# A change to a kernel

A Trainium2 kernel in raw Bass. Each change is traced through the code before it is run; then its result is given, and at the end why.

## The inputs

From the reference program:

~~~python
kernel_name = 'mk_adj_preln_d4_adj_r2_88bc3b'
~~~

The reference program's inputs, by name, type and shape:

~~~text
x: float32 [1354, 512]
adj: float32 [1354, 1354]
L1_gnn_adj_scaling_factor: float32 []
L1_gnn_weight: float32 [512, 512]
L1_gnn_wgt_alpha: float32 []
L1_gnn_act_alpha: float32 []
L1_gnn_act_alpha2: float32 []
L2_gnn_W1: float32 [512, 64]
L2_gnn_W2: float32 [64, 64]
L2_gnn_W3: float32 [512, 64]
L2_gnn_U1_0: float32 [512, 512]
L2_gnn_U1_1: float32 [512, 512]
L2_gnn_U2_0: float32 [512, 512]
L2_gnn_U2_1: float32 [512, 512]
L2_gnn_gamma: float32 [512]
L2_gnn_beta: float32 [512]
L3_gnn_W: float32 [8, 512, 64]
L3_gnn_a1: float32 [8, 64]
L3_gnn_a2: float32 [8, 64]
L3_gnn_W1: float32 [256, 512]
L3_gnn_b1: float32 [256]
L3_gnn_W2: float32 [128, 256]
L3_gnn_b2: float32 [128]
L3_gnn_W3: float32 [256, 128]
L3_gnn_b3: float32 [256]
L3_gnn_W4: float32 [512, 256]
L3_gnn_b4: float32 [512]
~~~

## The kernel

This version passes the check below. Parts that the changes do not touch are left out, as marked.

~~~python
import concourse.bass as bass
from concourse import mybir
F32 = mybir.dt.float32
BF16 = mybir.dt.bfloat16
ALU = mybir.AluOpType
ACT = mybir.ActivationFunctionType
AX_X = mybir.AxisListType.X
N, D, P = 1354, 512, 128
NT = -(-N // P)
NP = NT * P
DC = D // P
HEADS, HD, ATTN = 8, 64, 64
CHUNKS = [(0, 512), (512, 1024), (1024, N)]
MAGIC = 1.5 * 2.0 ** 23
ACT_LEVELS = 15.0
WGT_LEVELS = 7.0
LEAD_ROWS = ((range(0, 2), range(9, NT)),) * 2
OWN_ROWS = range(2, 9)
FIRST_PICK = 16
# ... lines 20 to 31 stand in the diff
        sup_done sup_a sup_b sup_c q_ready q_staged logits nmax exp_done pt_turned pt_copied
        att_done ln_stats ln_affine ln_tile pads_ready h3_ready h3_turned h3_copied g0_done g1_done qk_done
        g0_kept g1_kept xa_ready xa_turned xa_copied xu_done xu_kept g2_done qk2_done qk2_kept
        search_e search_s own_mid ctl lead_mid verdict lead_moved tally act_sum rk_ready g2_kept
        z_added qk_kept u_in x_spilled pick0 pick1 pick2 pick3 keep_ready gam_in beta_in x_beta
        x3_ready x_back h4_ready h4_turned h4_copied wh_done wh_kept wa_done wa_kept scores_done scores_kept mask_sign
        ed_turned ed_row wcat_in mask_done rows_out db0_in db1_in dmax_step dmax_kept ab_ready
        ab_turned ab_rows ab_out ab0_in ab1_in wh_staged low_ready t_ready t_own p_exp t_masked
        t_masked_own p_used h0_ready h1_ready head_kept sums_out sums_in inverses inv_in ev_b ev_c ev_exp enc_ready mlp_in
        o1_done o1_kept o2_done o2_kept o3_done o3_kept y4_done out_a out_ready out_stored
    """.split()
    S = {n: nc.alloc_semaphore(n) for n in sem_names}
    stage = {i: nc.alloc_semaphore(f"stage{i}_ended") for i in (10,)}
    WORDS = 53208
    arena = nc.alloc_sbuf_tensor("arena", [P, WORDS], F32)
# ... lines 47 to 53 left out
    def nodes(off):
        return view(off, NT * D).rearrange("p (t d) -> p t d", d=D)
    oF = [region(NT * D) for _ in range(4)]
    F = [nodes(o) for o in oF]
# ... lines 58 to 62 left out
    U = view(oU, 2 * DC * D).rearrange("p (u c d) -> p u c d", u=2, c=DC)
# ... lines 64 to 69 left out
    oXA = region(2 * D)
    XA = [view(oXA + b * D, D) for b in range(2)]
    oHT = region(2 * D)
    HT = [view(oHT + b * D, D) for b in range(2)]
# ... lines 74 to 76 left out
    scratch1 = view(oHT + D, N // 2).bitcast(BF16)
# ... lines 78 to 85 left out
    (deg, dinv, rsum, rinv, lna, lnb, rad, root, nmax, Zs, tau, lo, hi, Fm, mid, ge, kept, rk) = cols
# ... lines 87 to 93 left out
    bound, signs, base = deg, rsum, rad
    def bank(i, w=512):
        return ps[:, i * 512:i * 512 + w]
    wq = view(oF[3], 1024).bitcast(BF16).rearrange("p (c d) -> p c d", d=D)
# ... lines 98 to 103 left out
    w1t = view(oF[1], D)[0:ATTN, :]
    w2 = view(oF[1] + D, ATTN)[0:ATTN, :]
    stats = view(oQS, 6 * NT).rearrange("p (t s) -> p t s", s=6)
    lt = [view(oQS + 80 + i * NT, NT) for i in range(4)]
    A_PARTS = [[view(oE + (3 * i + b) * NP // 2, NP // 2).bitcast(BF16) for b in range(3)] for i in range(3)]
    a_left = view(oE + 9 * NP // 2, NP)
    q16 = view(oE + 11 * NP // 2, NT * D // 2).bitcast(BF16).rearrange("p (t d) -> p t d", d=D)
    mean_var = view(oQS + 80, 2 * NT).rearrange("p (t j) -> p t j", j=2)
# ... lines 112 to 118 left out
    gamma_b = view(oU + 2048, D)
    beta_b = view(oHT, D)
    Wa = view(oU + 2560, DC * 16).rearrange("p (c j) -> p c j", j=16)
    mask_raw = [QKT, view(oU + 2624, NP)]
    WT = view(oF[2], DC * D).rearrange("p (q d) -> p q d", d=D)
    a_heads = view(oF[2] + DC * D, 4 * DC).rearrange("p (q s u) -> p q s u", s=2, u=2)
    Wcat = view(oU, 2048).rearrange("p (c d) -> p c d", d=D)
# ... lines 126 to 161 left out
    def tiles(body, after_two=None):
        def run(e):
            body(0, 0, 0)
            body(1, 1, 0)
            if after_two:
                after_two()
            with e.Fori(1, NT // 2) as p:
                body(2 * p, 0, p)
                body(2 * p + 1, 1, p)
            body(NT - 1, 0, NT // 2)
# ... lines 172 to 186 left out
    def col(c, t):
        return c[:, bass.ds(t, 1)]
# ... lines 189 to 205 left out
    MOVES = TRIALS - PAIR
    block = nc.Block()
    with block:
        @block.sync
        def _(e):
            def at_block(t, b):
                e.dma_start(ST[b], ins["adjT_blocks"][bass.ds(t, 1), :, :].rearrange("o p n -> (o p) n")).then_inc(S[f"at{b}_in"], 16)
            def split_block(t):
                if t >= 2:
                    e.wait_ge(S["a_rest"], t - 1)
                e.dma_start(PT[t % 2], ins["adjT_blocks"][t:t + 1, :, :].rearrange("o p n -> (o p) n")).then_inc(S[f"row{t % 2}_in"], 16)
            def load_at_blocks(used, first=0):
                for t in range(first, NT):
                    two_back(e, S[used], t)
                    at_block(t, t % 2)
# ... lines 221 to 235 stand in the diff
            e.wait_ge(S["rsum_done"], NT)
            for t in range(NT):
                two_back(e, S["p1_product"], t)
                at_block(t, t % 2)
                if t == 1:
                    split_block(0)
                    split_block(1)
                if t in BLOCKS_AT:
                    split_block(2 + BLOCKS_AT.index(t))
            e.wait_ge(S["q_a"], 1)
            e.dma_start(U[:, 0], ins["L2_gnn_U1_0"].rearrange("(c p) d -> p c d", p=P)).then_inc(S["u_in"], 16)
            e.dma_start(U[:, 1], ins["L2_gnn_U1_1"].rearrange("(c p) d -> p c d", p=P)).then_inc(S["u_in"], 16)
            e.wait_ge(S["p1_product"], NT)
            at_block(0, 0)
# ... lines 250 to 257 left out
            e.dma_start(U[:, 0], ins["L2_gnn_U2_0"].rearrange("(c p) d -> p c d", p=P)).then_inc(S["u_in"], 16)
            e.dma_start(U[:, 1], ins["L2_gnn_U2_1"].rearrange("(c p) d -> p c d", p=P)).then_inc(S["u_in"], 16)
# ... lines 260 to 263 left out
            e.dma_start(gamma_b, ins["gamma_b"]).then_inc(S["gam_in"], 16)
            e.dma_start(F[1], spill.rearrange("(t p) d -> p t d", p=P)).then_inc(S["x_back"], 16)
            e.wait_ge(S["p4_product"], NT)
            e.dma_start(WT, ins["WT"].rearrange("p (q d) -> p q d", d=D)).then_inc(S["wcat_in"], 16)
            e.dma_start(a_heads, ins["a_heads"].rearrange("p (q s u) -> p q s u", s=2, u=2)).then_inc(S["wcat_in"], 16)
            e.dma_start(Wcat, ins["Wcat"].rearrange("(c p) m -> p c m", p=P)).then_inc(S["wcat_in"], 16)
            for t in range(NT):
                two_back(e, S["mask_sign"], t)
                e.dma_start(mask_raw[t % 2], ins["adj_rows"][t * P:(t + 1) * P, :]).then_inc(S[f"row{t % 2}_in"], 16)
            e.wait_ge(S["pt_turned"], 2 * NT)
            def load_mask_t(t):
                if t >= 2:
                    e.wait_ge(S["mask_sign"], NT + t - 1)
                e.dma_start(PT[t % 2], ins["adjT_rows"][t * P:(t + 1) * P, :]).then_inc(S[f"row{t % 2}_in"], 16)
# ... lines 278 to 282 left out
            for b in range(2):
                e.dma_start(DB[b], rows_dram[b:b + 1, 0:N].to_broadcast([P, N])).then_inc(S[f"db{b}_in"], 16)
            for h in range(2, HEADS):
# ... lines 286 to 288 left out
                e.dma_start(DB[h % 2], rows_dram[h:h + 1, 0:N].to_broadcast([P, N])).then_inc(S[f"db{h % 2}_in"], 16)
# ... lines 290 to 292 left out
            def load_ab(h, b):
                for i in range(2):
                    e.dma_start(AB[b][i], rows_dram[bass.ds(h + 8 + 8 * i, 1), 0:N].to_broadcast([P, N])).then_inc(S[f"ab{b}_in"], 16)
# ... lines 296 to 319 left out
            e.dma_start(m1, ins["M1"].rearrange("(c p) m -> p c m", p=P)).then_inc(S["mlp_in"], 16)
            e.dma_start(m2, ins["M2"].rearrange("(c p) m -> p c m", p=P)).then_inc(S["mlp_in"], 16)
            e.dma_start(m3, ins["M3"]).then_inc(S["mlp_in"], 16)
            e.dma_start(m4, ins["M4"].rearrange("(c p) m -> p c m", p=P)).then_inc(S["mlp_in"], 16)
            e.dma_start(b4b, ins["b4_b"]).then_inc(S["mlp_in"], 16)
            e.dma_start(bcols[:, 0:5], ins["bcols"]).then_inc(S["mlp_in"], 16)
# ... lines 326 to 333 left out
        def _(e):
            e.memset(ident, 0.0).then_inc(S["const_id0"], 1)
            e.memset(identb, 0.0).then_inc(S["const_id0"], 1)
            e.memset(ones, 1.0).then_inc(S["const_id0"], 1)
            e.memset(far, FAR).then_inc(S["const_id0"], 1)
            e.wait_ge(S["const_id0"], 3)
            e.affine_select(out=ident, in_=ident, compare_op=ALU.not_equal, fill=1.0, base=0,
                            pattern=[[-1, P]], channel_multiplier=1).then_inc(S["const_ready"], 1)
            e.affine_select(out=identb, in_=identb, compare_op=ALU.not_equal, fill=1.0, base=0,
                            pattern=[[-1, P]], channel_multiplier=1).then_inc(S["const_ready"], 1)
            e.wait_ge(S["beta_in"], 16)
            for t in range(NT):
                e.wait_ge(S["h3_ready"], t + 1)
                e.tensor_tensor(out=F[0][:, t, :], in0=F[0][:, t, :], in1=beta_b, op=ALU.add).then_inc(S["x_beta"], 1)
            e.wait_ge(S["ln_tile"], 2 * NT)
# ... lines 349 to 356 left out
            for s in range(2):
                e.wait_ge(S["exp_done"], NT * (s + 1))
                for g, rows in enumerate(LEAD_ROWS[s]):
# ... lines 360 to 363 left out
                    for j in range(TRIALS):
# ... lines 365 to 367 left out
                        step(e.tensor_scalar(ge[:, c], signs[:, c], float(N), mid[:, c], ALU.add, ALU.mult))
                        e.tensor_scalar(Fm[:, c], ge[:, c], 0.5, tau[:, c], ALU.mult, ALU.add).then_inc(S["tally"], 1)
            end_stage(e, 10)
            e.memset(encT[:, :, N:NP], 0.0)
            e.memset(QKT[:, N:NP], 1.0).then_inc(S["pads_ready"], 1)
            for h in range(HEADS):
                for i, k in enumerate(BY_POOL):
                    e.wait_ge(S["t_ready"], h * len(BY_POOL) + (i + 1))
                    e.tensor_tensor(out=TP[k % 4], in0=TP[k % 4], in1=maskT[:, k, 0:N], op=ALU.add).then_inc(S["t_masked"], 1)
        @block.scalar
        def _(e):
            roots = [0]
            def root_of(width_, first=0):
                roots[0] += 1
                e.wait_ge(S["sqrt_in"], roots[0])
# ... lines 383 to 403 stand in the diff
                two_back(e, S["sup_done"], t)
                e.activation(XIT[t % 2], bank(2 + t % 2, 256).bitcast(BF16), ACT.Copy).then_inc(S["xi_copied"], 1)
            def split_high(t):
                e.wait_ge(S[f"row{t % 2}_in"], ROWS_IN[t % 2] + 16 * (t // 2 + 1))
                if t >= 3:
                    e.wait_ge(S["p2_product"], t - 2)
                e.activation(A_PARTS[0][t % 3], PT[t % 2], ACT.Copy).then_inc(S["a_high"], 1)
            def split_mid(t):
                e.wait_ge(S["a_rest"], t + 1)
                e.activation(A_PARTS[1][t % 3], a_left, ACT.Copy).then_inc(S["a_mid"], 1)
            def relu_of(t, done):
                e.activation(F[1][:, t, :], F[0][:, t, :], ACT.Relu, scale=col(lna, t), bias=col(lnb, t)).then_inc(S[done], 1)
            for t in range(NT):
                if t:
                    copy_xi(t - 1)
                root_of(1, t)
                if t in SPLIT_AT:
                    split_high(SPLIT_AT.index(t))
                e.wait_ge(S["ln_tile"], t + 1)
# ... lines 423 to 432 left out
            for t in range(NT):
                if t + 3 < NT:
                    split_high(t + 3)
                root_of(1, t)
                if t + 3 < NT:
                    split_mid(t + 3)
                e.wait_ge(S["ln_tile"], NT + t + 1)
# ... lines 440 to 451 left out
            def softmax(s):
                def body(t, b, p):
                    if not isinstance(t, int) or t < NT - 1:
                        stage_q(s, t + 1, 1 - b)
                    e.wait_ge(S["nmax"], NT * s + t + 1)
                    e.activation(E[:, t, :], ps[:, b * 1536:b * 1536 + N], ACT.Exp, bias=col(nmax, t), accum_out=col(Zs, t)).then_inc(S["exp_done"], 1)
                return body
            def above(s, g, j):
# ... lines 460 to 467 left out
                e.activation(ACT_SCRATCH[0], E[:, t, :], ACT.Sign, bias=mid[:, t:t + 1],
                             accum_out=signs[:, t:t + 1]).then_inc(S["act_sum"], 1)
            def excess(s, g, j):
# ... lines 471 to 474 left out
                e.activation(ACT_SCRATCH[1], E[:, t, :], ACT.Relu, bias=mid[:, t:t + 1],
                             accum_out=bound[:, t:t + 1]).then_inc(S["act_sum"], 1)
            def judge(s, g, j):
# ... lines 478 to 481 left out
                e.activation(ge[:, t:t + 1], bound[:, t:t + 1], ACT.Sign, scale=-1.0, bias=Fm[:, t:t + 1]).then_inc(S["verdict"], 1)
            def move(s, g, j):
                t = LEAD_ROWS[s][g][j % PAIR]
                e.wait_ge(S["verdict"], TRIALS * (2 * s + g) + j + 1)
                e.activation(mid[:, t:t + 1], ge[:, t:t + 1], ACT.Identity, scale=width(j // PAIR + 1),
                             bias=mid[:, t:t + 1]).then_inc(S["lead_moved"], 1)
# ... lines 488 to 505 left out
            def scaled(t):
# ... lines 507 to 510 left out
                e.activation(XA[t % 2], bank(6 + t % 2), ACT.Identity, scale=rk[:, t:t + 1]).then_inc(S["xa_ready"], 1)
# ... lines 512 to 573 left out
            def mask_signs(t):
                e.wait_ge(S[f"row{t % 2}_in"], ROWS_AGAIN[t % 2] + 16 * (t // 2 + 1))
                e.wait_ge(S["keep_ready"], NT + (704 * (t + 1) - 1) // N + 1)
                e.activation(mneg[:, t, :], mask_raw[t % 2], ACT.Sign).then_inc(S["mask_sign"], 1)
            def mask_far(t):
                e.wait_ge(S["mask_sign"], t + 1)
                e.activation(mneg[:, t, :], mneg[:, t, :], ACT.Identity, scale=-FAR, bias=far).then_inc(S["mask_done"], 1)
            def mask_t_signs(t):
                e.wait_ge(S[f"row{t % 2}_in"], ROWS_LAST[t % 2] + 16 * (t // 2 + 1))
                e.wait_ge(S["keep_ready"], 2 * NT)
                e.activation(maskT[:, t, :], PT[t % 2], ACT.Sign).then_inc(S["mask_sign"], 1)
            def mask_t_far(t):
                e.wait_ge(S["mask_sign"], NT + t + 1)
                e.activation(maskT[:, t, :], maskT[:, t, :], ACT.Identity, scale=-FAR, bias=far).then_inc(S["mask_done"], 1)
            def masks(first, last):
                mask_signs(first)
                for t in range(first + 1, last):
                    mask_signs(t)
# ... lines 592 to 598 stand in the diff
                e.wait_ge(S["h4_turned"], t + 1)
                e.activation(F[1][:, t, :], bank(t % 2), ACT.Copy).then_inc(S["h4_copied"], 1)
            def keep_scores(first, last):
                e.wait_ge(S["scores_done"], last)
                e.activation(both[:, first:last, :].rearrange("p t j -> p (t j)"), score_cols(first, last), ACT.Copy).then_inc(S["scores_kept"], 1)
            def keep_wh(t):
                e.wait_ge(S["wh_done"], t + 1)
                e.activation(Wh[:, t, :], bank(t % 2), ACT.Copy).then_inc(S["wh_kept"], 1)
            masks(0, 4)
            turned(1, 6)
            root_of(4, 0)
            masks(4, 7)
            turned(1, 7)
            masks(7, 10)
            turned(1, 8)
            root_of(4, 0)
            root_of(3, 4)
# ... lines 616 to 622 left out
            root_of(3, 4)
            root_of(2, 7)
            h4(1, 4, 7)
            root_of(2, 7)
            root_of(1, 9)
# ... lines 628 to 631 left out
            root_of(1, 9)
            keep_h4(7)
            root_of(1, 10)
            h4(3, 9, 10)
            keep_h4(8)
            root_of(1, 10)
# ... lines 638 to 655 left out
            def head(h):
# ... lines 657 to 660 left out
                for k in range(NT):
# ... lines 662 to 666 left out
                    e.activation(PP[k % 4], TP[k % 4], ACT.Exp, bias=ed2[:, k, h:h + 1]).then_inc(S["p_exp"], 1)
# ... lines 668 to 688 left out
            for m in range(2):
                e.wait_ge(S["o1_done"], m + 1)
                e.activation(o1T[:, m, :], ps[:, m * 1536:m * 1536 + NP], ACT.Relu, bias=bcols[:, m:m + 1]).then_inc(S["o1_kept"], 1)
            e.wait_ge(S["o2_done"], 1)
            e.activation(o2T, ps[:, 0:NP], ACT.Relu, bias=bcols[:, 2:3]).then_inc(S["o2_kept"], 1)
            for m in range(2):
                e.wait_ge(S["o3_done"], m + 1)
                off = (1 - m) * 1536
                e.activation(o3T[:, m, :], ps[:, off:off + NP], ACT.Relu, bias=bcols[:, 3 + m:4 + m]).then_inc(S["o3_kept"], 1)
        @block.vector
        def _(e):
            chain = [0]
            roots = [0]
            def link(ins_):
                chain[0] += 1
                ins_.then_inc(S["link"], 1)
                e.wait_ge(S["link"], chain[0])
            def ts(out_, in_, s1, s2, op0, op1=None):
                if op1 is None:
                    return e.tensor_scalar(out_, in_, s1, None, op0)
                return e.tensor_scalar(out_, in_, s1, s2, op0, op1)
            def inverse_root(w, dst, first=0):
                r, q = root[:, first:first + w], rad[:, first:first + w]
                roots[0] += 1
                e.wait_ge(S["sqrt_out"], roots[0])
                link(e.reciprocal(dst, r))
                link(e.tensor_tensor(out=dst, in0=dst, in1=q, op=ALU.mult))
                link(e.tensor_tensor(out=dst, in0=dst, in1=r, op=ALU.add))
                link(ts(dst, dst, 0.5, None, ALU.mult))
                link(e.reciprocal(dst, dst))
            def layer_norm_stats(src):
# ... lines 720 to 736 stand in the diff
                link(ts(w_cen, w_raw, small[:, 1:2], None, ALU.subtract))
                e.scalar_tensor_tensor(out=w_raw, in0=w_cen, scalar=1.0, in1=w_cen, op0=ALU.mult, op1=ALU.mult,
                                       accum_out=small[:, 2:3]).then_inc(S["wsq_ready"], 1)
            def weight_levels():
                e.wait_ge(S["wtot2_done"], 1)
                ts(rad[:, 0:1], bank(4, 1), 1.0 / (D * D - 1), None, ALU.mult).then_inc(S["sqrt_in"], 1)
                inverse_root(1, small[:, 3:4])
                e.wait_ge(S["scal_in"], 16)
                link(e.reciprocal(small[:, 4:8], scal[:, 0:4]))
                link(ts(w_cen, w_cen, small[:, 3:4], small[:, 5:6], ALU.mult, ALU.mult))
                link(ts(w_cen, w_cen, -1.0, 1.0, ALU.max, ALU.min))
                link(ts(w_cen, w_cen, WGT_LEVELS, MAGIC, ALU.mult, ALU.add))
                link(ts(wq.rearrange("p c d -> p (c d)"), w_cen, MAGIC, None, ALU.subtract))
                link(e.tensor_tensor(out=small[:, 8:9], in0=scal[:, 1:2], in1=scal[:, 2:3], op=ALU.mult))
                link(ts(small[:, 8:9], small[:, 8:9], 1.0 / (ACT_LEVELS * WGT_LEVELS), None, ALU.mult))
# ... lines 752 to 761 stand in the diff
                e.scalar_tensor_tensor(out=Smat[:, t, :], in0=ST[b], scalar=0.0, in1=PT[b], op0=ALU.add, op1=ALU.add,
                                       accum_out=col(deg, t)).then_inc(S["deg_done"], 1)
            def start_root(t):
                e.wait_ge(S["deg_done"], t + 1)
                link(ts(col(deg, t), col(deg, t), 0.5, 1.0, ALU.mult, ALU.add))
                e.tensor_scalar(col(rad, t), col(deg, t), 1e-30, None, ALU.max).then_inc(S["sqrt_in"], 1)
            def scale_h(t):
                inverse_root(1, col(dinv, t), t)
                link(e.scalar_tensor_tensor(out=col(dinv, t), in0=col(deg, t), scalar=0.0, in1=col(dinv, t), op0=ALU.is_gt, op1=ALU.mult))
# ... lines 771 to 779 stand in the diff
            link(ts(rinv, rsum, 1.0, 1e-12, ALU.add, ALU.max))
            link(e.reciprocal(rinv, rinv))
            e.wait_ge(S["w_in"], 16)
            e.tensor_reduce(out=small[:, 0:1], in_=w_raw, op=ALU.add, axis=AX_X).then_inc(S["wsum_ready"], 1)
            for t in range(NT):
                b = t % 2
                e.wait_ge(S["l0_product"], t + 1)
                if t >= 2:
                    e.wait_ge(S["l0_scaled"], t - 1)
                e.scalar_tensor_tensor(out=XA[b], in0=bank(t % 8), scalar=0.5, in1=F[1][:, t, :], op0=ALU.mult, op1=ALU.add).then_inc(S["l0_half"], 1)
                e.wait_ge(S["l0_half"], NT + t + 1)
                ts(F[2][:, t, :], XA[b], col(dinv, t), None, ALU.mult).then_inc(S["l0_scaled"], 1)
                if t == EARLY - 1:
# ... lines 793 to 809 stand in the diff
                    e.wait_ge(S["a_low"], t)
                e.tensor_tensor(out=a_left, in0=PT[t % 2], in1=A_PARTS[0][t % 3], op=ALU.subtract).then_inc(S["a_rest"], 1)
            def split_low(t):
                e.wait_ge(S["a_mid"], t + 1)
                if t >= 3:
                    e.wait_ge(S["p2_product"], t - 2)
                e.tensor_tensor(out=A_PARTS[2][t % 3], in0=a_left, in1=A_PARTS[1][t % 3], op=ALU.subtract).then_inc(S["a_low"], 1)
            def quantise_input(t):
                b = t % 2
                e.wait_ge(S["h1_ready"], t + 1)
                two_back(e, S["q_ready"], t)
                ts(QT[b], F[1][:, t, :], small[:, 6:7], 1.0, ALU.mult, ALU.min).then_inc(S["q_a"], 1)
                e.wait_ge(S["q_a"], t + 1)
                ts(SQ[b], QT[b], ACT_LEVELS, MAGIC, ALU.mult, ALU.add).then_inc(S["q_b"], 1)
                e.wait_ge(S["q_b"], t + 1)
                two_back(e, S["xi_turned"], t)
                ts(XI[b], SQ[b], MAGIC, None, ALU.subtract).then_inc(S["xi_ready"], 1)
            def quantise_support(t):
                b = t % 2
                e.wait_ge(S["sup_done"], t + 1)
                ts(QT[b], bank(4 + b), small[:, 8:9], 0.0, ALU.mult, ALU.max).then_inc(S["sup_a"], 1)
                e.wait_ge(S["sup_a"], t + 1)
                ts(SQ[b], QT[b], small[:, 7:8], 1.0, ALU.mult, ALU.min).then_inc(S["sup_b"], 1)
                e.wait_ge(S["sup_b"], t + 1)
                ts(QT[b], SQ[b], ACT_LEVELS, MAGIC, ALU.mult, ALU.add).then_inc(S["sup_c"], 1)
                e.wait_ge(S["sup_c"], t + 1)
                ts(q16[:, t, :], QT[b], MAGIC, None, ALU.subtract).then_inc(S["q_ready"], 1)
            for t in range(NT):
                e.wait_ge(S["p1_product"], t + 1)
                e.tensor_tensor(out=F[0][:, t, :], in0=bank(t % 2), in1=F[0][:, t, :], op=ALU.add).then_inc(S["p1_added"], 1)
                e.wait_ge(S["p1_added"], t + 1)
# ... lines 841 to 847 stand in the diff
                if t in SPLIT_AT:
                    split_low(SPLIT_AT.index(t))
            quantise_support(NT - 2)
            quantise_support(NT - 1)
            for t in range(NT):
                e.wait_ge(S["p2_product"], t + 1)
                e.scalar_tensor_tensor(out=F[0][:, t, :], in0=bank(6 + t % 2), scalar=small[:, 9:10], in1=F[0][:, t, :],
                                       op0=ALU.mult, op1=ALU.add).then_inc(S["p2_added"], 1)
                e.wait_ge(S["p2_added"], t + 1)
# ... lines 857 to 863 stand in the diff
                def body(t, b, p):
                    e.wait_ge(S["logits"], NT * s + t + 1)
                    e.tensor_reduce(out=col(nmax, t), in_=ps[:, b * 1536:b * 1536 + N], op=ALU.max, axis=AX_X, negate=True).then_inc(S["nmax"], 1)
                return body
            passes, mids = [0], [0]
            def halve(rows, r):
                own, cs, before = len(rows), slice(rows[0], rows[-1] + 1), passes[0]
                for j, t in enumerate(rows):
                    if passes[0] >= 2:
                        e.wait_ge(S["search_e"], passes[0] - 1)
                    e.scalar_tensor_tensor(out=OWN_SCRATCH[passes[0] % 2], in0=E[:, t, :], scalar=mid[:, t:t + 1], in1=E[:, t, :],
                                           op0=ALU.is_gt, op1=ALU.mult, accum_out=Fm[:, t:t + 1]).then_inc(S["search_e"], 1)
                    passes[0] += 1
                    if j == 0:
                        ts(base[:, cs], mid[:, cs], width(r + 1), None, ALU.subtract).then_inc(S["search_s"], 1)
# ... lines 879 to 882 left out
                e.scalar_tensor_tensor(out=mid[:, cs], in0=ge[:, cs], scalar=width(r), in1=base[:, cs],
                                       op0=ALU.mult, op1=ALU.add).then_inc(S["own_mid"], 1)
                e.wait_ge(S["own_mid"], mids[0])
            def begin_own(rows):
                cs = slice(rows[0], rows[-1] + 1)
                link(ts(tau[:, cs], Zs[:, cs], P_TOP, None, ALU.mult))
                link(e.memset(mid[:, cs], 0.5))
            def end_own(rows):
                cs = slice(rows[0], rows[-1] + 1)
                link(e.tensor_copy(lo[:, cs], mid[:, cs]))
                link(ts(hi[:, cs], mid[:, cs], 2.0 ** -ROUNDS, None, ALU.add))
            def end_lead(s, g):
                cs = slice(LEAD_ROWS[s][g][0], LEAD_ROWS[s][g][-1] + 1)
                e.wait_ge(S["verdict"], TRIALS * (2 * s + g + 1))
                link(ts(lo[:, cs], ge[:, cs], 0.0, 2.0 ** -ROUNDS, ALU.is_lt, ALU.mult))
                link(e.tensor_tensor(out=hi[:, cs], in0=lo[:, cs], in1=mid[:, cs], op=ALU.subtract))
                link(ts(lo[:, cs], hi[:, cs], 2.0 ** -ROUNDS, None, ALU.subtract))
            def add_p3(t):
                e.wait_ge(S["p3_product"], t + 1)
                e.wait_ge(S["g0_kept"], t + 1)
                e.scalar_tensor_tensor(out=F[2][:, t, :], in0=bank(6 + t % 2), scalar=rinv[:, t:t + 1], in1=F[2][:, t, :],
                                       op0=ALU.mult, op1=ALU.add).then_inc(S["p3_added"], 1)
            def add_p4(t):
                e.wait_ge(S["p4_product"], t + 1)
                e.wait_ge(S["xu_kept"], t + 1)
                e.scalar_tensor_tensor(out=F[0][:, t, :], in0=bank(6 + t % 2), scalar=rinv[:, t:t + 1], in1=F[0][:, t, :],
                                       op0=ALU.mult, op1=ALU.add).then_inc(S["p4_added"], 1)
            def add_attention(t):
                e.wait_ge(S["att_done"], NT + t + 1)
                e.wait_ge(S["rk_ready"], NT + t + 1)
                e.scalar_tensor_tensor(out=F[0][:, t, :], in0=bank(6 + t % 2), scalar=rk[:, t:t + 1], in1=F[0][:, t, :],
                                       op0=ALU.mult, op1=ALU.add).then_inc(S["z_added"], 1)
                e.wait_ge(S["z_added"], t + 1)
                layer_norm_stats(F[0])(t, t % 2, 0)
            def mark(ins_):
                chain[0] += 1
                ins_.then_inc(S["link"], 1)
            def variances(first, last):
                for t in range(first, last):
                    mark(e.bn_aggr(out=mean_var[:, t, :], in_=stats[:, t, :]))
                e.wait_ge(S["link"], chain[0])
                ts(rad[:, first:last], mean_var[:, first:last, 1], 0.25, 0.25 * EPS, ALU.mult, ALU.add).then_inc(S["sqrt_in"], 1)
            def inverse_deviations(first, last):
                r, q, dst = root[:, first:last], rad[:, first:last], lna[:, first:last]
                roots[0] += 1
                e.wait_ge(S["sqrt_out"], roots[0])
                link(e.reciprocal(dst, r))
                link(e.tensor_tensor(out=dst, in0=dst, in1=q, op=ALU.mult))
# ... lines 931 to 937 stand in the diff
                e.wait_ge(S["gam_in"], 16)
                for t in range(first, last):
                    mark(e.scalar_tensor_tensor(out=F[0][:, t, :], in0=F[0][:, t, :], scalar=mean_var[:, t, 0:1], in1=gamma_b,
                                                op0=ALU.subtract, op1=ALU.mult))
                e.wait_ge(S["link"], chain[0])
                e.wait_ge(S["x_back"], 16)
                for t in range(first, last):
                    e.scalar_tensor_tensor(out=F[0][:, t, :], in0=F[0][:, t, :], scalar=col(lna, t), in1=F[1][:, t, :],
                                           op0=ALU.mult, op1=ALU.add).then_inc(S["x3_ready"], 1)
            def x3_begin(first, last):
                e.wait_ge(S["x3_ready"], last)
                for t in range(first, last):
                    mark(e.bn_stats(out=stats[:, t, :], in_=F[0][:, t, :]))
                e.wait_ge(S["link"], chain[0])
                variances(first, last)
            def x3_end(first, last):
                inverse_deviations(first, last)
                e.scalar_tensor_tensor(out=lnb[:, first:last], in0=mean_var[:, first:last, 0], scalar=-1.0, in1=lna[:, first:last],
                                       op0=ALU.mult, op1=ALU.mult).then_inc(S["ln_affine"], 1)
            def select(s, t, b, in_bracket):
# ... lines 958 to 961 left out
                e.scalar_tensor_tensor(out=Pt, in0=Et, scalar=col(hi, t), in1=Et, op0=ALU.is_gt, op1=ALU.mult,
                                       accum_out=col(Fm, t)).then_inc(S["pick0"], 1)
                e.wait_ge(S["pick0"], n + 1)
                e.tensor_tensor(out=Rem[b], in0=col(tau, t), in1=col(Fm, t), op=ALU.subtract).then_inc(S["pick1"], 1)
                e.scalar_tensor_tensor(out=Et, in0=Et, scalar=col(lo, t), in1=Et, op0=in_bracket, op1=ALU.mult).then_inc(S["pick1"], 1)
                e.wait_ge(S["pick1"], 2 * n + 2)
                e.tensor_tensor_scan(sc[:, 1:N + 1], Et, Pt, 0.0, ALU.add, ALU.subtract).then_inc(S["pick2"], 1)
# ... lines 969 to 971 left out
                e.scalar_tensor_tensor(out=Pt, in0=Pt, scalar=1.0, in1=Et, op0=ALU.mult, op1=ALU.max,
                                       accum_out=col(kept, t)).then_inc(S["keep_ready"], 1)
                e.wait_ge(S["keep_ready"], n + 1)
                e.reciprocal(col(rk, t), col(kept, t)).then_inc(S["rk_ready"], 1)
# ... lines 976 to 1033 left out
            def dmax(b, h):
                for t in range(NT):
# ... lines 1036 to 1039 left out
                    e.tensor_tensor_reduce(out=junk[t % len(junk)], in0=DB[b], in1=mneg[:, t, 0:N], scale=1.0, scalar=4 * FAR,
                                           op0=ALU.add, op1=ALU.max, accum_out=Dst[b][:, t:t + 1]).then_inc(S["dmax_step"], 1)
# ... lines 1042 to 1044 left out
            for h in range(HEADS):
                e.wait_ge(S[f"db{h % 2}_in"], 16 * (h // 2 + 1))
# ... lines 1047 to 1052 left out
            link(e.tensor_tensor(out=c1, in0=Dm, in1=es, op=ALU.add))
            link(e.scalar_tensor_tensor(out=c2, in0=c1, scalar=ALPHA, in1=c1, op0=ALU.mult, op1=ALU.max))
            link(e.tensor_tensor(out=abc[:, :, 0:8], in0=es, in1=c2, op=ALU.subtract))
            link(e.scalar_tensor_tensor(out=abc[:, :, 8:16], in0=es, scalar=ALPHA, in1=c2, op0=ALU.mult, op1=ALU.subtract))
            link(ts(ed8, ed, 1.0 - ALPHA, None, ALU.mult))
            ts(ed2, ed, ALPHA, None, ALU.mult).then_inc(S["ab_ready"], 1)
# ... lines 1059 to 1062 left out
            def invert(pair):
                e.wait_ge(S["sums_in"], 16 * (pair + 1))
                e.reciprocal(by_node, by_node).then_inc(S["inverses"], 1)
# ... lines 1066 to 1069 left out
            def divide_last(pair):
                e.wait_ge(S["head_kept"], 12 * (pair + 1))
                e.reciprocal(sums, sums).then_inc(S["inverses"], 1)
# ... lines 1073 to 1075 left out
            def clip(pair):
# ... lines 1077 to 1079 left out
                ts(neg, heads2, 0.0, None, ALU.min).then_inc(S["ev_c"], 1)
            def elu(pair):
                e.wait_ge(S["ev_exp"], pair + 1)
                dst = encT[:, pair, 0:N]
                e.scalar_tensor_tensor(out=dst, in0=neg, scalar=-1.0, in1=heads2, op0=ALU.add, op1=ALU.max).then_inc(S["enc_ready"], 1)
            def head(h):
                b = h % 2
                e.wait_ge(S[f"ab{b}_in"], 32 * (h // 2 + 1))
# ... lines 1088 to 1091 left out
                for k in range(NT):
                    ring_free(e, S["p_exp"], h, k)
                    e.scalar_tensor_tensor(out=TP[k % 4], in0=AB[b][0], scalar=ed8[:, k, h:h + 1], in1=low,
                                           op0=ALU.add, op1=ALU.max).then_inc(S["t_own" if k in BY_VECTOR else "t_ready"], 1)
                    if k - 1 in BY_VECTOR:
# ... lines 1097 to 1099 left out
                        e.tensor_tensor(out=T, in0=T, in1=maskT[:, k - 1, 0:N], op=ALU.add).then_inc(S["t_masked_own"], 1)
# ... lines 1101 to 1108 left out
            def finish(t, b, p):
                e.wait_ge(S["y4_done"], t + 1)
                two_back(e, S["out_ready"], t)
                e.tensor_tensor(out=XA[b], in0=bank(6 + b), in1=b4b, op=ALU.add).then_inc(S["out_a"], 1)
                e.wait_ge(S["out_a"], t + 1)
                e.tensor_tensor(out=F[0][:, t, :], in0=XA[b], in1=F[0][:, t, :], op=ALU.add).then_inc(S["out_ready"], 1)
            tiles(finish)(e)
        @block.tensor
        def _(e):
            def product(acc, lhs, rhs, last_open=False):
                for k in range(NT):
                    last = e.matmul(acc, lhs[:, k, :], rhs[:, k, :], start=(k == 0), stop=(k == NT - 1 and not last_open))
                return last
            def adjacency_product(name, rhs, base_bank, loads_before, free, with_self):
                def body(t, b, p):
                    e.wait_ge(S[f"at{b}_in"], 16 * (loads_before[b] + p + 1))
                    two_back(e, S[free], t)
                    last = product(bank(base_bank + b), STk[b], rhs, with_self)
                    if with_self:
                        last = e.matmul(bank(base_bank + b), ident, rhs[:, t, :], start=False, stop=True)
                    last.then_inc(S[f"{name}_product"], 1)
                return body
            e.wait_ge(S["const_id0"], 3)
            e.wait_ge(S["const_ready"], 2)
            e.wait_ge(S["attn_w_in"], 48)
# ... lines 1134 to 1146 stand in the diff
                    e.wait_ge(S["l0_half"], NT + 4)
                    e.matmul(bank(3, 1), ones, small[:, 0:1], start=True, stop=True).then_inc(S["wtot_done"], 1)
                if t == EARLY + 1:
                    e.wait_ge(S["wsq_ready"], 1)
                    e.wait_ge(S["l0_half"], NT + 5)
                    e.matmul(bank(4, 1), ones, small[:, 2:3], start=True, stop=True).then_inc(S["wtot2_done"], 1)
            for t in range(EARLY, NT):
                if t >= 8:
                    e.wait_ge(S["l0_half"], NT + t - 7)
                for k in range(NT):
                    last = e.matmul(bank(t % 8), Smat[:, k, t * P:(t + 1) * P], F[1][:, k, :], start=(k == 0), stop=(k == NT - 1))
                last.then_inc(S["l0_product"], 1)
                sum_weights(t)
            e.wait_ge(S["l0_scaled"], NT)
            def turn_xi(t):
# ... lines 1162 to 1231 left out
            def logits(s):
                def body(t, b, p):
                    e.wait_ge(S["q_staged"], NT * s + t + 1)
                    two_back(e, S["exp_done"], t, NT * s)
                    for a, z in CHUNKS:
                        last = e.matmul(ps[:, b * 1536 + a:b * 1536 + z], QS[b], QKT[:, a:z], start=True, stop=True)
                    last.then_inc(S["logits"], 1)
                return body
# ... lines 1240 to 1408 left out
def kernel(**inputs):
# ... lines 1410 to 1423 left out
    arrays = {
# ... lines 1425 to 1434 left out
        "gamma_b": broad(g["L2_gnn_gamma"]), "beta_b": broad(g["L2_gnn_beta"]),
        "Wcat": np.ascontiguousarray(g["L3_gnn_W"].transpose(1, 0, 2)).reshape(D, HEADS * HD),
        "WT": np.ascontiguousarray(g["L3_gnn_W"].reshape(4, 2, D, HD).transpose(1, 3, 0, 2)).reshape(P, 4 * D),
# ... lines 1438 to 1445 left out
    ins = {n: nc.dram_tensor(n, a.shape, mb.dt.from_np(a.dtype), kind="ExternalInput").ap() for n, a in arrays.items()}
    out = nc.dram_tensor("out", [N, D], F32, kind="ExternalOutput").ap()
    spill = nc.dram_tensor("x_spill", [NP, D], F32, kind="Internal").ap()
    rows = nc.dram_tensor("score_rows", [24, NP], F32, kind="Internal").ap()
    build(nc, ins, out, spill, rows)
    r = run(nc, [arrays], core_ids=[0])
    return r.results[0]["out"]
~~~

## The check

Each version is built for the chip and then run in the instruction-level simulator with its race detector on. The run must end, and the outputs must be finite and agree with the reference within bounds. A version can fail by a data race, a semaphore race, a deadlock, NaN or inf, wrong values, a read of memory that it has not written, or a refusal by the build. The simulator fills memory that was never written with NaN and refuses most reads of bytes that still belong to an earlier tile.

## Change 1, to the kernel above

~~~diff
--- before.py
+++ after.py
@@ -20,12 +20,13 @@
 ROUNDS = 24
 P_TOP = 0.9
 EPS = 1e-5
-EARLY = 7
+EARLY = 8
+X_PARTS = {0: 1, 1: 3, 3: NT}
 FAR = -1.0e30
 ALPHA = 0.2
 def build(nc, ins, out, spill, rows_dram):
     sem_names = """
-        const_id0 const_ready x_in scal_in w_in attn_w_in wsum_ready wtot_done wsq_ready wtot2_done
+        const_id0 const_ready x0_in x1_in x3_in scal_in w_in attn_w_in wsum_ready wtot_done wsq_ready wtot2_done
         w12_done w12_kept sqrt_in sqrt_out link row0_in row1_in deg_done rsum_done l0_product
         l0_scaled l0_half at0_in at1_in p1_product p1_added a_high a_rest a_mid a_low p2_product
         p2_added p3_product p3_added p4_product p4_added q_a q_b xi_ready xi_turned xi_copied
@@ -221,15 +222,17 @@
             e.dma_start(w1t, ins["W1T"]).then_inc(S["attn_w_in"], 16)
             e.dma_start(w2, ins["L2_gnn_W2"]).then_inc(S["attn_w_in"], 16)
             e.dma_start(WQK[:, :, ATTN:], ins["L2_gnn_W3"].rearrange("(c p) m -> p c m", p=P)).then_inc(S["attn_w_in"], 16)
-            e.dma_start(beta_b, ins["beta_b"]).then_inc(S["beta_in"], 16)
-            e.dma_start(F[0], ins["x"].rearrange("(t p) d -> p t d", p=P)).then_inc(S["x_in"], 16)
             for t in range(NT):
                 b = t % 2
+                if t in X_PARTS:
+                    last = X_PARTS[t]
+                    e.dma_start(F[0][:, t:last, :], ins["x"][t * P:last * P, :].rearrange("(t p) d -> p t d", p=P)).then_inc(S[f"x{t}_in"], 16)
                 if t >= 2:
                     e.wait_ge(S["deg_done"], t - 1)
                     e.wait_ge(S["rsum_done"], t - 1)
                 e.dma_start(ST[b], ins["adj_rows"][t * P:(t + 1) * P, :]).then_inc(S[f"row{b}_in"], 16)
                 e.dma_start(PT[b], ins["adjT_rows"][t * P:(t + 1) * P, :]).then_inc(S[f"row{b}_in"], 16)
+            e.dma_start(beta_b, ins["beta_b"]).then_inc(S["beta_in"], 16)
             e.dma_start(scal[:, 0:5], ins["scalars"]).then_inc(S["scal_in"], 16)
             e.dma_start(w_raw.rearrange("p (c d) -> p c d", d=D), ins["L1_gnn_weight"].rearrange("(c p) d -> p c d", p=P)).then_inc(S["w_in"], 16)
             e.wait_ge(S["deg_done"], NT)
@@ -383,21 +386,16 @@
                 e.activation(root[:, first:first + width_], rad[:, first:first + width_], ACT.Sqrt).then_inc(S["sqrt_out"], 1)
             e.wait_ge(S["w12_done"], 1)
             e.activation(WQK[:, :, 0:ATTN], ps[:, 7 * 512:7 * 512 + DC * ATTN].rearrange("p (c m) -> p c m", m=ATTN), ACT.Copy).then_inc(S["w12_kept"], 1)
-            def norm_relu(ready, i):
-                e.wait_ge(S["ln_affine"], i + 1)
-                def body(t, b, p):
-                    e.activation(F[1][:, t, :], F[0][:, t, :], ACT.Relu, scale=col(lna, t), bias=col(lnb, t)).then_inc(S[ready], 1)
-                return body
-            root_of(NT)
-            h0 = norm_relu("h0_ready", 0)
             for t in range(NT):
                 b = t % 2
-                h0(t, b, 0)
+                root_of(1, t)
+                e.wait_ge(S["ln_affine"], t + 1)
+                e.activation(F[1][:, t, :], F[0][:, t, :], ACT.Relu, scale=col(lna, t), bias=col(lnb, t)).then_inc(S["h0_ready"], 1)
+                root_of(1, t)
                 e.wait_ge(S[f"row{b}_in"], 32 * (t // 2 + 1))
                 if t >= 1:
                     e.wait_ge(S["rsum_done"], t)
                 e.activation(F[2][:, 0:3, :].rearrange("p t d -> p (t d)")[:, 0:NP], ST[b], ACT.Copy, accum_out=col(rsum, t)).then_inc(S["rsum_done"], 1)
-                root_of(1, t)
             root_of(1)
             def copy_xi(t):
                 e.wait_ge(S["xi_turned"], t + 1)
@@ -592,7 +590,7 @@
                     mask_far(t - 1)
                 mask_far(last - 1)
             def h4(group, first, last):
-                e.wait_ge(S["ln_affine"], group + 2)
+                e.wait_ge(S["ln_affine"], NT + group + 1)
                 for t in range(first, last):
                     e.activation(F[1][:, t, :], F[0][:, t, :], ACT.Relu, scale=col(lna, t), bias=col(lnb, t)).then_inc(S["h4_ready"], 1)
             def keep_h4(t):
@@ -720,17 +718,6 @@
                 def body(t, b, p):
                     e.bn_stats(out=stats[:, t, :], in_=src[:, t, :]).then_inc(S["ln_stats"], 1)
                 return body
-            def layer_norm_columns(i):
-                e.wait_ge(S["ln_stats"], NT * (i + 1))
-                me, se, mo, so = (stats[:, :, j] for j in (1, 2, 4, 5))
-                link(e.tensor_tensor(out=lt[0], in0=me, in1=mo, op=ALU.add))
-                link(e.tensor_tensor(out=lt[1], in0=me, in1=mo, op=ALU.subtract))
-                link(e.tensor_tensor(out=lt[1], in0=lt[1], in1=lt[1], op=ALU.mult))
-                link(e.tensor_tensor(out=lt[2], in0=se, in1=so, op=ALU.add))
-                link(ts(lt[2], lt[2], 1.0 / D, EPS, ALU.mult, ALU.add))
-                e.scalar_tensor_tensor(out=rad, in0=lt[1], scalar=0.25, in1=lt[2], op0=ALU.mult, op1=ALU.add).then_inc(S["sqrt_in"], 1)
-                inverse_root(NT, lna)
-                e.scalar_tensor_tensor(out=lnb, in0=lt[0], scalar=-0.5, in1=lna, op0=ALU.mult, op1=ALU.mult).then_inc(S["ln_affine"], 1)
             def weight_spread():
                 e.wait_ge(S["wtot_done"], 1)
                 link(ts(small[:, 1:2], bank(3, 1), 1.0 / (D * D), None, ALU.mult))
@@ -752,10 +739,17 @@
                 link(e.tensor_tensor(out=small[:, 9:10], in0=scal[:, 0:1], in1=small[:, 4:5], op=ALU.mult))
                 link(e.tensor_tensor(out=small[:, 9:10], in0=small[:, 9:10], in1=scal[:, 3:4], op=ALU.mult))
                 link(ts(small[:, 9:10], small[:, 9:10], 1.0 / ACT_LEVELS, None, ALU.mult))
-            e.wait_ge(S["x_in"], 16)
-            for t in range(NT):
-                layer_norm_stats(F[0])(t, t % 2, 0)
-            layer_norm_columns(0)
+            def norm_begin(t):
+                link(e.bn_stats(out=stats[:, t, :], in_=F[0][:, t, :]))
+                link(e.bn_aggr(out=mean_var[:, t, :], in_=stats[:, t, :]))
+                ts(col(rad, t), mean_var[:, t, 1:2], 0.25, 0.25 * EPS, ALU.mult, ALU.add).then_inc(S["sqrt_in"], 1)
+            def norm_end(t, done):
+                roots[0] += 1
+                e.wait_ge(S["sqrt_out"], roots[0])
+                link(e.reciprocal(col(lna, t), col(root, t)))
+                link(e.scalar_tensor_tensor(out=col(lna, t), in0=col(lna, t), scalar=col(rad, t), in1=col(root, t), op0=ALU.mult, op1=ALU.add))
+                link(e.reciprocal(col(lna, t), col(lna, t)))
+                e.tensor_scalar(col(lnb, t), mean_var[:, t, 0:1], col(lna, t), -1.0, ALU.mult, ALU.mult).then_inc(S[done], 1)
             def sum_rows(t):
                 b = t % 2
                 e.wait_ge(S[f"row{b}_in"], 32 * (t // 2 + 1))
@@ -771,9 +765,13 @@
                 e.wait_ge(S["h0_ready"], t + 1)
                 ts(F[1][:, t, :], F[1][:, t, :], col(dinv, t), None, ALU.mult).then_inc(S["l0_half"], 1)
             for t in range(NT):
-                sum_rows(t)
+                if t in X_PARTS:
+                    e.wait_ge(S[f"x{t}_in"], 16)
+                norm_begin(t)
                 if t:
                     scale_h(t - 1)
+                sum_rows(t)
+                norm_end(t, "ln_affine")
                 start_root(t)
             scale_h(NT - 1)
             e.wait_ge(S["rsum_done"], NT)
@@ -793,17 +791,6 @@
                     weight_spread()
                 if t == EARLY + 1:
                     weight_levels()
-            def norm_begin(t):
-                link(e.bn_stats(out=stats[:, t, :], in_=F[0][:, t, :]))
-                link(e.bn_aggr(out=mean_var[:, t, :], in_=stats[:, t, :]))
-                ts(col(rad, t), mean_var[:, t, 1:2], 0.25, 0.25 * EPS, ALU.mult, ALU.add).then_inc(S["sqrt_in"], 1)
-            def norm_end(t):
-                roots[0] += 1
-                e.wait_ge(S["sqrt_out"], roots[0])
-                link(e.reciprocal(col(lna, t), col(root, t)))
-                link(e.scalar_tensor_tensor(out=col(lna, t), in0=col(lna, t), scalar=col(rad, t), in1=col(root, t), op0=ALU.mult, op1=ALU.add))
-                link(e.reciprocal(col(lna, t), col(lna, t)))
-                e.tensor_scalar(col(lnb, t), mean_var[:, t, 0:1], col(lna, t), -1.0, ALU.mult, ALU.mult).then_inc(S["ln_tile"], 1)
             def split_left(t):
                 e.wait_ge(S["a_high"], t + 1)
                 if t:
@@ -841,7 +828,7 @@
                 norm_begin(t)
                 if t >= 2:
                     quantise_support(t - 2)
-                norm_end(t)
+                norm_end(t, "ln_tile")
                 if t in SPLIT_AT:
                     split_left(SPLIT_AT.index(t))
                 quantise_input(t)
@@ -857,7 +844,7 @@
                 norm_begin(t)
                 if t + 3 < NT:
                     split_left(t + 3)
-                norm_end(t)
+                norm_end(t, "ln_tile")
                 if t + 3 < NT:
                     split_low(t + 3)
             def row_max(s):
@@ -931,7 +918,7 @@
                 link(e.tensor_tensor(out=dst, in0=dst, in1=r, op=ALU.add))
                 link(e.reciprocal(dst, dst))
             def y_begin(first, last):
-                e.wait_ge(S["ln_stats"], NT + last)
+                e.wait_ge(S["ln_stats"], last)
                 variances(first, last)
             def y_end(first, last):
                 inverse_deviations(first, last)
@@ -1134,13 +1121,13 @@
             for c in range(DC):
                 last = e.matmul(bank(7)[:, c * ATTN:(c + 1) * ATTN], w1t[:, c * P:(c + 1) * P], w2, start=True, stop=True)
             last.then_inc(S["w12_done"], 1)
+            e.wait_ge(S["w12_kept"], 1)
             for k in range(NT):
                 e.wait_ge(S["l0_half"], k + 1)
                 for t in range(EARLY):
                     last = e.matmul(bank(t), Smat[:, k, t * P:(t + 1) * P], F[1][:, k, :], start=(k == 0), stop=(k == NT - 1))
                     if k == NT - 1:
                         last.then_inc(S["l0_product"], 1)
-            e.wait_ge(S["w12_kept"], 1)
             def sum_weights(t):
                 if t == EARLY:
                     e.wait_ge(S["wsum_ready"], 1)
~~~

### Trace

**Step 1. Hunks in order.**
1. `EARLY` goes from 7 to 8. `X_PARTS` is new. `x_in` becomes `x0_in x1_in x3_in`.
2. Sync: x is loaded into F[0] in three parts inside the row loop, and the `beta_b` DMA moves after that loop.
3. Scalar: `norm_relu` and `root_of(NT)` go. Each t has two `root_of(1, t)` and waits `ln_affine` t + 1.
4. `h4` waits `NT + group + 1` on `ln_affine`.
5. `layer_norm_columns` goes.
6. `norm_begin`/`norm_end(t, done)` move up and replace the whole-tensor statistics.
7. The first Vector loop is reordered.
8. The old definitions go, and the callers pass "ln_tile".
9. `y_begin` waits `last` on `ln_stats`.
10. Tensor: `w12_kept` is awaited before the early products, which now use banks 0 to 7.

**Step 2. x parts.** NT = 11. At t = 0 the slice is `F[0][:, 0:1, :]` from rows 0 to 127; at t = 1 tiles 1 and 2; at t = 3 tiles 3 to 10, rows 384 to 1407. The parts cover every tile once, and the old whole rearrange with p = 128 already needed a multiple of 128 rows. Vector runs `if t in X_PARTS: e.wait_ge(S[f"x{t}_in"], 16)` before `norm_begin(t)`; tile 2 is covered by x1, tiles 4 to 10 by x3. Each part has its own semaphore, so 16 means that this part landed, as the Trainium skill's DMA page requires of in-flight transfers. Scalar reads F[0] only after `ln_affine`, which Vector raises after those waits. No printed line still names `x_in`.

**Step 3. Do the square-root counts stay paired?** Vector's increments of `sqrt_in`: norm_begin(0) 1, start_root(0) 2, norm_begin(1) 3, start_root(1) 4, and so on to start_root(10) 22. Vector's waits on `sqrt_out`: norm_end(0) 1, scale_h(0) 2, norm_end(1) 3, scale_h(1) 4, up to norm_end(10) 21 and scale_h(10) 22. Scalar alternates in the same order: 1 norm, 2 degree, 3 norm. The weight root is 23 on both sides (`root_of(1)` after Scalar's loop, `inverse_root(1, small[:, 3:4])` in `weight_levels`). The p1 loop starts at 24 on both. Each number names the same column on both engines.

**Step 4. rad and root columns are used twice per t. Can one use overwrite the other?** `norm_begin(t)` writes rad column t and Scalar writes root column t. `norm_end(t)` reads both in `link`ed instructions, and each link waits for completion. Its last instruction reads only mean_var and lna. `start_root(t)` then writes rad column t; Scalar's first read of it completed before `sqrt_out` was raised. Scalar's second write of root column t waits for that `sqrt_in`, which follows Vector's awaited reads. norm_begin(t+1), issued before scale_h(t), touches column t+1 only. `weight_levels` writes rad column 0 after scale_h(0) finished its linked reads. Ordered throughout.

**Step 5. Read-after-write on Vector.** The Trainium skill's Vector page warns that program order does not make a same-engine read safe. In `norm_begin`, bn_stats and bn_aggr are both linked before the next read. In `norm_end`, both reciprocals and the middle instruction are linked. `start_root` waits `deg_done` and links its first write. No exposed pair remains here. mean_var occupies words 80 to 101 of the QS region, inside the space that `lt` used in this phase before, and stats is unchanged.

**Step 6. Is there a cycle?**
- t = 0: Vector waits x0, then row0, then root 1; Scalar, past `w12_done`, supplies root 1. Scalar's relu needs `ln_affine` 1 from norm_end(0). Root 2 needs start_root(0), which needs nothing later from Scalar. Then Scalar sums ST[0].
- t = 1: scale_h(0) needs root 2 and `h0_ready` 1, both before Scalar's row sum. sum_rows(1) needs row1, issued without a wait. norm_end(1) needs root 3, after Scalar's row sum 0, which needs only row0.
- t = 3: x3 is issued after Sync's t = 2 waits, `deg_done` 1 and `rsum_done` 1, both already supplied by work of t = 0.
- t = 5: Sync needs `deg_done` 4 and `rsum_done` 4, from tiles up to 3. Vector in its t = 4 body needs root 9, which Scalar takes after row sum 3.
- t = 10: Sync needs 9 of each, from tiles up to 8. The final scale_h(10) needs root 22, before the last row sum.
Progress continues on every trip.

**Step 7. F[1] and F[2].** w1t and w2 lie in F[1]; Scalar waits `w12_done` before its first relu, so the matmuls have finished reading them. scale_h waits `h0_ready` t + 1 before scaling in place. Scalar's row-sum output in F[2] is followed by Vector's `rsum_done` NT wait before F[2] is used.

**Step 8. Bank 7.** w12 writes bank(7), and Scalar copies it out with `w12_kept`. Tensor now executes `e.wait_ge(S["w12_kept"], 1)` before any product into banks 0 to 7. Scalar's copy waits only on `w12_done`, already issued by Tensor. The eight groups interleaved over k each have their own bank, so no `first_mm` clears another group's bits, the hazard of the PSUM page of the Trainium skill.

**Step 9. Late products and weight sums with EARLY = 8.** t = 8 writes bank 0 after l0_half NT + 1 = 12; t = 9 bank 1 after 13; t = 10 bank 2 after 14. sum_weights(8) waits l0_half 15, which is Vector's read of bank 3, and writes bank 3. sum_weights(9) waits 16 and writes bank 4. Vector after its t = 7 trip has raised l0_half to 19, then weight_spread waits `wtot_done`: Tensor needs only 15 for that. After t = 9, weight_levels waits `wtot2_done`, which needs `wsq_ready` from weight_spread and 16. No cycle. Neither bank 3 nor 4 is rewritten in this loop, and Tensor waits `l0_scaled` NT, after weight_levels' read of bank 4.

**Step 10. Changed counts.** `ln_affine` reaches 11 in the first loop; x3_end adds one per group, so group g needs 12 + g, equal to `NT + group + 1`. `ln_stats` is now raised by add_attention alone, so tile `last - 1` is counted by `last`. `ln_tile` still reaches 2 * NT, which GpSimd waits for. Correct.

**Step 11. beta_b.** GpSimd still waits `beta_in` 16 before reading it. The old load was issued earlier and its data had to survive until h3, so a printed user of HT in between is not seen; unseen lines about HT are not judged. The DMA's place after the loop depends on waits that step 6 closes.

**Step 12. Values.** rad = 0.25(var + eps), root = sqrt(rad), lna = 1/(rad/root + root) = 1/sqrt(var + eps), lnb = -mean·lna. A zero padding row gives a positive rad. This matches the removed formula. The operands are [P, 1] fp32 columns in SBUF, legal for Vector.

**Step 13. Weighing.** No fault was found. The riskiest new access is the early product into bank 7, closed by the moved `w12_kept` wait; next is the double use of rad and root, closed by the links in `norm_end`. The residual doubt is in left-out lines that might name a removed function or semaphore. The forecast is that the version will pass.

Verdict before the run: it passes the check (chance of passing: 90 in 100).

### Result

The version passed the check.

## Why change 1 passed

A near version failed with a semaphore race:

~~~text
SemaphoreRace: DVE (I-4521) waits for semaphore $102 x_in >= 16, which can be met by SP (I-55) (incremented it to 16) and also by SP (I-61) (incremented it to 48): on hardware the wait may pass after either.
~~~

From that version to this one:

~~~diff
--- before.py
+++ after.py
@@ -22,9 +22,10 @@
 EPS = 1e-5
 EARLY = 8
+X_PARTS = {0: 1, 1: 3, 3: NT}
 FAR = -1.0e30
 ALPHA = 0.2
 def build(nc, ins, out, spill, rows_dram):
     sem_names = """
-        const_id0 const_ready x_in scal_in w_in attn_w_in wsum_ready wtot_done wsq_ready wtot2_done
+        const_id0 const_ready x0_in x1_in x3_in scal_in w_in attn_w_in wsum_ready wtot_done wsq_ready wtot2_done
         w12_done w12_kept sqrt_in sqrt_out link row0_in row1_in deg_done rsum_done l0_product
         l0_scaled l0_half at0_in at1_in p1_product p1_added a_high a_rest a_mid a_low p2_product
@@ -224,5 +225,7 @@
             for t in range(NT):
                 b = t % 2
-                e.dma_start(F[0][:, t, :], ins["x"][t * P:(t + 1) * P, :]).then_inc(S["x_in"], 16)
+                if t in X_PARTS:
+                    last = X_PARTS[t]
+                    e.dma_start(F[0][:, t:last, :], ins["x"][t * P:last * P, :].rearrange("(t p) d -> p t d", p=P)).then_inc(S[f"x{t}_in"], 16)
                 if t >= 2:
                     e.wait_ge(S["deg_done"], t - 1)
@@ -763,5 +766,6 @@
                 ts(F[1][:, t, :], F[1][:, t, :], col(dinv, t), None, ALU.mult).then_inc(S["l0_half"], 1)
             for t in range(NT):
-                e.wait_ge(S["x_in"], 16 * (t + 1))
+                if t in X_PARTS:
+                    e.wait_ge(S[f"x{t}_in"], 16)
                 norm_begin(t)
                 if t:
~~~

The likeliest break was the input load, now split while rows stream. The near version sent one DMA per tile, all with `.then_inc(S["x_in"], 16)`. Sync waits first at t = 2, after that trip's x load, so three x DMAs could be in flight. Vector waited `e.wait_ge(S["x_in"], 16 * (t + 1))`, at t = 0 for 16. The message names two SP instructions that can meet it, I-55 reaching 16 and I-61 reaching 48; that I-61 is tile 2's load is likely, from 3 × 16.

The deciding rule is on the skill's DMA page: a DMA's 16 counts arrive engine by engine, so with a shared semaphore later DMAs' early counts can pass the wait before the first has landed. Message and page agree.

Here `S[f"x{t}_in"]` gives `x0_in`, `x1_in` and `x3_in` one DMA each, and Vector waits 16 on the same name before `norm_begin(t)`. `X_PARTS = {0: 1, 1: 3, 3: NT}` covers tiles 0, 1 to 2 and 3 to 10 once, so only the right load can meet each wait. The simulator run shows no race in this version; a chip run is not run.

The trace in hindsight. The forecast was right. Step 2 decided it: one semaphore per part, so 16 means that part landed. The message shows the alternative failing. Recounted: 22 square roots before the weight root 23, `l0_half` waits 12, 13, 14, then 15 and 16 for the sums, `ln_affine` 12 + g, and the parts' rows; all agree with the code. Step 11 rested on left-out lines for users of HT, and step 13 left the same doubt about unseen names; the pass settles both for the simulator. Step 13 put bank 7 first as the riskiest access, while the near failure lay in the x loads that step 2 had closed.

To carry over. When one load is split into several DMAs whose consumers wait part by part, check that each part in flight has its own semaphore; a running count on a shared one does not say which part landed.
